# Rebalancing of a fused GAT and layer-norm kernel: adjacency loads in pairs of row blocks, a new split of the compare tiles between two engines, and closing arithmetic moved from the Vector engine to GpSimd

A Trainium2 kernel in raw Bass, reviewed for correctness before it was run.

## The reference

~~~python
import numpy as np
import jax
import jax.numpy as jnp
def _softmax(x, axis=-1):
    return jax.nn.softmax(x, axis=axis)
def _gelu(x):
    return jax.nn.gelu(x, approximate=True)
def _silu(x):
    return jax.nn.silu(x)
def _sigmoid(x):
    return jax.nn.sigmoid(x)
def _layernorm(x, axis=-1, eps=1e-05):
    m = jnp.mean(x, axis=axis, keepdims=True)
    v = jnp.var(x, axis=axis, keepdims=True)
    return (x - m) / jnp.sqrt(v + eps)
def _scatter_add(tgt, idx, src, axis=0):
    return tgt.at[idx].add(src)
def _segment_sum(src, seg, n):
    return jax.ops.segment_sum(src, seg, n)
kernel_name = 'mk_adj_resnorm_d1_adj_r2_20b569'
def setup_inputs(seed: int=0):
    np.random.seed(seed)
    _w = jnp.asarray
    def _rec_inputs():
        import jax
        import jax.numpy as jnp
        _gk = jax.random.key(seed)
        x = 0.0002141 + 1 * jax.random.normal(jax.random.fold_in(_gk, 1), (8192, 128), jnp.float32)
        _a = jax.random.bernoulli(jax.random.fold_in(_gk, 2), 0.000976562, (8192, 8192))
        _a = jnp.logical_or(_a, jnp.swapaxes(_a, -1, -2))
        _a = jnp.logical_or(_a, jnp.eye(8192, dtype=bool))
        adj = _a.astype(jnp.int32)
        return (x, adj)
    x, adj = _rec_inputs()
    def _L0_gnn_setup():
        import jax, jax.numpy as jnp
        import numpy as np
        N, IN_DIM, OUT_DIM, K = (3072, 128, 32, 4)
        NEG_SLOPE = 0.2
        key = jax.random.key(seed)
        k1, k2, k3, k4 = jax.random.split(key, 4)
        h = jax.random.normal(k1, (N, IN_DIM), dtype=jnp.float32)
        adj = jax.random.randint(k2, (N, N), 0, 2, dtype=jnp.int32)
        W = jax.random.normal(k3, (OUT_DIM * K, IN_DIM), dtype=jnp.float32) * (1.414 / np.sqrt(IN_DIM))
        a = jax.random.normal(k4, (K, 2 * OUT_DIM), dtype=jnp.float32) * (1.414 / np.sqrt(OUT_DIM))
        return {'h': h, 'adj': adj, 'W': W, 'a': a}
    _L0_gnn_all = _L0_gnn_setup()
    _L0_gnn_in = {k: v for k, v in _L0_gnn_all.items() if k in ('W', 'a')}
    del _L0_gnn_all
    return {'x': x, 'adj': adj, 'L0_gnn_W': _L0_gnn_in['W'], 'L0_gnn_a': _L0_gnn_in['a']}
def reference(x, adj, L0_gnn_W, L0_gnn_a):
    import jax
    import jax.numpy as jnp
    def _L0_gnn_ref(h, adj, W, a):
        import jax, jax.numpy as jnp
        import numpy as np
        N, IN_DIM, OUT_DIM, K = (3072, 128, 32, 4)
        NEG_SLOPE = 0.2
        n = h.shape[0]
        Wh = (h @ W.T).reshape(n, K, OUT_DIM).transpose(1, 0, 2)
        a1 = a[:, :OUT_DIM]
        a2 = a[:, OUT_DIM:]
        score_src = jnp.einsum('knd,kd->kn', Wh, a1)[:, :, None]
        score_dst = jnp.einsum('knd,kd->kn', Wh, a2)[:, None, :]
        e = jax.nn.leaky_relu(score_src + score_dst, NEG_SLOPE)
        e = jnp.where((adj == 0)[None, :, :], -jnp.inf, e)
        alpha = jax.nn.softmax(e, axis=-1)
        alpha = jnp.nan_to_num(alpha, nan=0.0)
        h_prime = jnp.einsum('kij,kjd->kid', alpha, Wh)
        return h_prime.transpose(1, 0, 2).reshape(n, K * OUT_DIM)
    x = _layernorm(x + _L0_gnn_ref(x, adj, L0_gnn_W, L0_gnn_a), axis=-1)
    return x
_drawn_inputs = setup_inputs
def setup_inputs(seed=0):
    import zlib
    import numpy as np
    out = dict(_drawn_inputs(seed))
    spreads = {}
    factors = {}
    for name, (base, spread) in spreads.items():
        noise = np.random.default_rng([zlib.crc32(name.encode()), seed]).standard_normal(out[name].shape)
        drawn = base * np.exp(spread * noise) if base else spread * noise
        out[name] = jnp.asarray(drawn.astype(out[name].dtype))
    for name, factor in factors.items():
        out[name] = (out[name] * factor).astype(out[name].dtype)
    return out
~~~

## The kernel before

This version passed the check below.

~~~python
from contextlib import ExitStack
import concourse.bass as bass
from concourse import mybir
def gat_layernorm(nc, x, adj, W, a, out):
    fp32, bf16, fp16, i32 = mybir.dt.float32, mybir.dt.bfloat16, mybir.dt.float16, mybir.dt.int32
    u8, i8, fp8 = mybir.dt.uint8, mybir.dt.int8, mybir.dt.float8e4
    ALU = mybir.AluOpType
    ACT = mybir.ActivationFunctionType
    AX = mybir.AxisListType
    P = 128
    N, D_IN = x.shape
    HEADS, D_OUT = a.shape[0], a.shape[1] // 2
    D_ALL = HEADS * D_OUT
    SLOPE, EPS = 0.2, 1e-5
    STEEP = 2.0 ** 40
    EXPONENT_BITS = 0x7F800000
    TINY = 1e-37
    U, E = 2, 2
    IB = U * E
    ROWS = IB * P
    GROUPS = N // ROWS
    JB = N // P
    PAIRS = JB // E
    QUADS = PAIRS // U
    XT = N // ROWS
    CP = 8
    NC = 2
    CHUNK = CP * E * P
    EDGE_UNITS = (1, 2, 3, 4)
    CQ = CP // U
    RINGS = HEADS // 2
    NS = 3
    PLACES = QUADS + NS
    MIDDLE = PLACES // 2
    NL = 2
    NT = 3
    AHEAD = 2
    WORDS = ROWS * E // 4 * U
    HC = D_OUT + 1
    BP, FP = 2, 2
    LOW = 2.0 ** 11
    BC, FC = BP * HC, FP * HC
    CH = BC + FC
    CHUNKS = IB * HEADS
    SUMS_OF = 2 * CHUNKS
    PER_BANK = 512 // BC
    BANKS = -(-SUMS_OF // PER_BANK)
    USED = PER_BANK * BC
    BANKS_G = -(-CHUNKS // PER_BANK)
    assert BANKS == 5
    assert BC == FC
    PC = D_ALL + 2 * HEADS
    TJ = 512 // (HEADS * HC)
    UNITS = -(-JB // TJ)
    NU = 3
    NX = 4
    def tiles(t):
        n_act = 3 if t % 4 == 1 else 2
        every = [(u, e) for u in range(U) for e in range(E)]
        return every[:n_act], every[n_act:]
    EARLY = 4
    assert RINGS == U
    FIRST = [(q, r, u, e) for q in range(QUADS) for r in range(RINGS) for u in range(U) for e in range(E)]
    early_pool = FIRST[:30]
    early_act = {m: FIRST[30 + n] for n, m in enumerate(range(EARLY, UNITS, 2))}
    rest_first = FIRST[len(early_pool) + len(early_act):]
    PER_PAIR = -(-len(rest_first) // (PAIRS - 1))
    def first_tiles(t):
        own = rest_first[t * PER_PAIR:(t + 1) * PER_PAIR]
        return own[0::2], own[1::2]
    ctx = ExitStack()
    with ctx:
        def sb(name, shape, dt):
            return ctx.enter_context(nc.sbuf_tensor(name, shape, dt))
        def sem(name):
            return ctx.enter_context(nc.semaphore(name))
        G_words = sb("G", [P, JB, HEADS * BC], fp16)
        G = G_words[:, :, :].rearrange("p j (h s c) -> p j h s c", h=HEADS, s=BP)
        F = sb("F", [P, JB, HEADS, FP, HC], fp16)
        s_two = sb("s_two", [P, 2, RINGS, 2, ROWS], fp32)
        edge = sb("edge", [P, NC, IB, CHUNK], i8)
        kept = sb("kept", [P, RINGS, PLACES + NS, WORDS], i32)
        rest = sb("rest", [P, NL, 2, WORDS], i32)
        y = sb("y", [P, IB, D_IN], fp32)
        edge16 = edge[:, :, :, :].bitcast(bf16)
        kept_u8, kept_f8 = (kept[:, :, :, :].bitcast(dt).rearrange("p r n (u i e) -> p r n u i e", u=U, e=E) for dt in (u8, fp8))
        rest_f8 = rest[:, :, :, :].bitcast(fp8).rearrange("p n s (u i e) -> p n s u i e", u=U, e=E)
        S_words = rest[:, :, :, :].rearrange("p n s w -> p (n s w)").bitcast(fp32)
        w_sb, identf, proj = S_words[:, 0:D_IN], S_words[:, D_IN:D_IN + P], S_words[:, D_IN + P:D_IN + P + PC]
        a_blk = sb("a_blk", [P, 2 * HEADS], fp32)
        identb = sb("identb", [P, P], bf16)
        zeros = sb("zeros", [P, 2], bf16)
        a_col = sb("a_col", [P, 2], fp32)
        sd = sb("sd", [P, 2, JB, HEADS], fp32)
        d_steep, ratio = sd[:, 0], sd[:, 1]
        x_sb = kept[:, :, :, :].rearrange("p r n w -> p (r n w)")[:, 0:XT * IB * D_IN].bitcast(fp32).rearrange("p (t b f) -> p t b f", t=XT, b=IB)
        Bv, Fv = (s_two[:, 1, r, 0, 0:JB * HEADS].rearrange("p (j h) -> p j h", h=HEADS) for r in range(2))
        d_part = sb("d_part", [P, HEADS], fp32)
        d_max = sb("d_max", [P, HEADS], fp32)
        wh_part = kept[:, 1, 0, 0:2 * XT].bitcast(fp32)
        wh_big = sb("wh_big", [P, 2], fp32)
        sigma = sb("sigma", [P, 2], fp32)
        late = sb("late", [P, max(2 * CHUNKS * HC, NX * ROWS + 2 * P)], fp32)
        xT = late[:, 0:NX * ROWS].rearrange("p (n r) -> p n r", n=NX)
        zs = late[:, 0:JB * HEADS].rearrange("p (j h) -> p j h", h=HEADS)
        left = late[:, JB * HEADS:JB * HEADS + NU * TJ * HEADS * HC].rearrange("p (n j h c) -> p n j h c", n=NU, h=HEADS, c=HC)
        s_rows = late[:, NX * ROWS:NX * ROWS + 2 * P].rearrange("p (n r) -> p n r", n=2)
        FIRST_AT = JB * HEADS + NU * TJ * HEADS * HC
        s_first = (y[:, :, :].rearrange("p b f -> p (b f)"), late[:, FIRST_AT:FIRST_AT + ROWS])
        sum_G, sum_F = (late[:, n * CHUNKS * HC:(n + 1) * CHUNKS * HC].rearrange("p (k c) -> p k c", c=HC) for n in range(2))
        rden = sb("rden", [P, IB, HEADS], fp32)
        stats = sb("stats", [P, IB, 6], fp32)
        mv = sb("mv", [P, IB, 2], fp32)
        rstd = sb("rstd", [P, IB], fp32)
        eps_t = sb("eps_t", [P, 1], fp32)
        shift = sb("shift", [P, IB], fp32)
        half_t = sb("half_t", [P, IB], fp32)
        minus_mean = sb("minus_mean", [P, IB], fp32)
        Wh = G_words[:, :, :].bitcast(fp32)[:, :, 0:HEADS * HC].rearrange("p j (h c) -> p j h c", h=HEADS)
        bank = [ctx.enter_context(nc.psum_tensor(f"bank{n}", [P, 512], fp32)) for n in range(8)]
        acc, pre, tr = bank[0:BANKS], bank[0:2 * NU], bank[2 * NU:8]
        edge_bank = [bank[6], bank[7], bank[5]]
        wide_G, wide_F = ([pre[2 * n + k][:, 0:TJ * HEADS * HC].rearrange("p (j h c) -> p j h c", h=HEADS, c=HC)
                           for n in range(NU)] for k in range(2))
        edgeT16 = [t[:, 0:WORDS].bitcast(bf16) for t in edge_bank]
        edgeT = [t[:, 0:WORDS].bitcast(i32).unsqueeze(1).to_broadcast([P, 2, WORDS]) for t in edge_bank]
        sT = nc.dram_tensor("sT_scratch", [HEADS, N], fp32, kind="Internal").ap()
        x_v = x.rearrange("(t u p e) f -> t p u e f", u=U, p=P, e=E)
        o_v = out.rearrange("(t u p e) f -> t p u e f", u=U, p=P, e=E)
        adj_v = adj.rearrange("(g u p e) (c n) -> g c p u e n", u=U, p=P, e=E, n=CHUNK)
        sT_rows = sT.rearrange("h (n j p) -> n j h p", n=2, p=P)
        def blocks(t):
            return t.rearrange("p (u e) f -> p u e f", u=U)
        consts_set = sem("consts_set")
        w_loaded = sem("w_loaded")
        a_set = sem("a_set")
        x_loaded = [sem(f"x_loaded{n}") for n in range(XT)]
        xT_psum = sem("xT_psum")
        xT_copied = sem("xT_copied")
        wT_psum = sem("wT_psum")
        proj_set = sem("proj_set")
        wh_psum = sem("wh_psum")
        wh_copied = sem("wh_copied")
        sT_psum = sem("sT_psum")
        s_copied = sem("s_copied")
        s_stored = sem("s_stored")
        two_loaded = [sem(f"two_loaded{n}") for n in range(2)]
        first_loaded = sem("first_loaded")
        d_part_set = sem("d_part_set")
        d_max_set = sem("d_max_set")
        args_set = sem("args_set")
        d_set = sem("d_set")
        exps_set = sem("exps_set")
        wide_set = sem("wide_set")
        G0_set = sem("G0_set")
        F0_set = sem("F0_set")
        left_set = sem("left_set")
        G1_set = sem("G1_set")
        f_set = sem("f_set")
        edge_loaded = [sem(f"edge_loaded{n}") for n in range(NC)]
        transposed = sem("transposed")
        act_compared = sem("act_compared")
        pool_compared = sem("pool_compared")
        step_set = sem("step_set")
        step_done = sem("step_done")
        rest_set = sem("rest_set")
        rest_done = sem("rest_done")
        acc_done = sem("acc_done")
        acc_taken = sem("acc_taken")
        res_loaded = sem("res_loaded")
        var_set = sem("var_set")
        small_taken = sem("small_taken")
        low_set = sem("low_set")
        top_set = sem("top_set")
        rden_set = sem("rden_set")
        sum_set = sem("sum_set")
        rstd_set = sem("rstd_set")
        shift_set = sem("shift_set")
        y_set = sem("y_set")
        stored = sem("stored")
        dve_chain = sem("dve_chain")
        def place_of(n):
            return n // PER_BANK, n % PER_BANK * BC
        def sums_in(b):
            return min(PER_BANK, SUMS_OF - b * PER_BANK)
        def pair_no(g, t):
            return g * PAIRS + t
        def quad_and_ring(k):
            return k // RINGS, k % RINGS
        def unit(m):
            return slice(m * TJ, min(m * TJ + TJ, JB))
        def places(q):
            n = q % PLACES
            return n + (NS if n >= MIDDLE else 0), MIDDLE + q % NS
        def both(q, n):
            a, b = places(n)[0], places(q)[1]
            return slice(min(a, b), max(a, b) + 1, abs(b - a)), a < b
        block = ctx.enter_context(nc.Block())
        LEAD = 4
        CLOSING = (7, 9, 17, 19)
        FINISH, DEVIATION, SCALED = 12, 28, 31
        STORE, RESIDUAL, S_PAIRS = 8, 14, (12, 16)
        def done(n):
            return n + LEAD
        @block.sync
        def _(sync):
            sync.sem_inc(stored, 16 * LEAD)
            sync.dma_start(w_sb, W[:, :]).then_inc(w_loaded, 16)
            for side in range(2):
                sync.dma_start(a_col[:, side:side + 1], a[:, side * D_OUT:(side + 1) * D_OUT].rearrange("h (c o) -> h c o", o=1)
                               ).then_inc(w_loaded, 16)
            for t in range(XT):
                sync.dma_start(blocks(x_sb[:, t]), x_v[t]).then_inc(x_loaded[t], 16)
            def load_first(r):
                sync.dma_start(s_first[r], sT[2 * r + 1, 0:ROWS].unsqueeze(0).to_broadcast([P, ROWS])).then_inc(first_loaded, 16)
            def load_two(g, r):
                n = min(2, GROUPS - g)
                to = s_two[:, g % 2, r, 0:n].rearrange("p g i -> p (g i)")
                sync.dma_start(to, sT[2 * r + g % 2, g * ROWS:(g + n) * ROWS].unsqueeze(0).to_broadcast([P, n * ROWS])
                               ).then_inc(two_loaded[g % 2], 16)
            def store_rows(g):
                sync.wait_ge(y_set, done(g + 1))
                sync.dma_start(o_v[g], blocks(y)).then_inc(stored, 16)
            def load_rows(g):
                if g == 0:
                    sync.wait_ge(rest_done, PAIRS)
                else:
                    sync.wait_ge(stored, 16 * done(g))
                sync.dma_start(blocks(y), x_v[g]).then_inc(res_loaded, 16)
            for n in range(2):
                sync.wait_ge(s_copied, n + 1)
                sync.dma_start(sT_rows[n], s_rows[:, n]).then_inc(s_stored, 16)
            sync.wait_ge(s_stored, 32)
            for r in range(RINGS):
                load_first(r)
            for r in range(RINGS):
                load_two(0, r)
            for g in range(GROUPS):
                for t in range(PAIRS):
                    if t == STORE and g > 1:
                        store_rows(g - 2)
                    if t == RESIDUAL and g > 0:
                        load_rows(g - 1)
                    if t in S_PAIRS and g + 1 < GROUPS:
                        if g == 0:
                            sync.wait_ge(wide_set, UNITS)
                            sync.wait_ge(G1_set, UNITS)
                        sync.wait_ge(rest_done, pair_no(g, 0) + 1)
                        load_two(g + 1, S_PAIRS.index(t))
            store_rows(GROUPS - 2)
            load_rows(GROUPS - 1)
            store_rows(GROUPS - 1)
            sync.wait_ge(stored, 16 * done(GROUPS))
        @block.gpsimd
        def _(pool):
            nc.gpsimd.memset(a_blk[:, :], 0.0)
            nc.gpsimd.memset(zeros[:, :], 0.0)
            nc.gpsimd.memset(eps_t[:, :], EPS)
            nc.gpsimd.memset(half_t[:, :], -0.5)
            nc.gpsimd.memset(Wh[:, :, :, D_OUT], 1.0)
            nc.gpsimd.memset(identb[:, :], 0.0)
            nc.gpsimd.memset(identf, 0.0).then_inc(consts_set, 1)
            pool.wait_ge(consts_set, 1)
            nc.gpsimd.affine_select(out=identb[:, :], in_=identb[:, :], compare_op=ALU.not_equal, fill=1.0,
                                    base=0, pattern=[[-1, P]], channel_multiplier=1).then_inc(consts_set, 1)
            nc.gpsimd.affine_select(out=identf, in_=identf, compare_op=ALU.not_equal, fill=1.0,
                                    base=0, pattern=[[-1, P]], channel_multiplier=1).then_inc(consts_set, 1)
            def load_edges(c, b):
                if c >= NC and b == 0:
                    pool.wait_ge(transposed, (c - NC + 1) * CQ)
                nc.gpsimd.dma_start(edge[:, c % NC, b], adj_v[c // (PAIRS // CP), c % (PAIRS // CP), :, b // E, b % E]
                                    ).then_inc(edge_loaded[c % NC], 16)
            def compare(out, scores, j, h):
                return nc.gpsimd.tensor_scalar(out, scores, STEEP, d_steep[:, j, h:h + 1], ALU.mult, ALU.add)
            def compare_first(q, r, u, e):
                return compare(kept_u8[:, r, places(q)[0], u, :, e], s_first[r], q * IB + u * E + e, 2 * r + 1)
            def per_row(v, width):
                return v.rearrange("p b h -> p (b h)").unsqueeze(2).to_broadcast([P, CHUNKS, width])
            def close(g, part):
                if part == 0:
                    pool.wait_ge(acc_taken, done((g + 2) * BANKS))
                    nc.gpsimd.tensor_tensor(sum_F, sum_F, per_row(ratio[:, g * IB:(g + 1) * IB, :], HC), ALU.mult).then_inc(low_set, 1)
                elif part == 1:
                    pool.wait_ge(low_set, g + 1)
                    nc.gpsimd.tensor_tensor(sum_G, sum_G, sum_F, ALU.add).then_inc(top_set, 1)
                elif part == 2:
                    pool.wait_ge(rden_set, g + 1)
                    nc.gpsimd.tensor_tensor(sum_G[:, :, 0:D_OUT], sum_G[:, :, 0:D_OUT],
                                            per_row(rden[:, :, :], D_OUT), ALU.mult).then_inc(sum_set, 1)
                else:
                    pool.wait_ge(sum_set, 2 * g + 1)
                    pool.wait_ge(res_loaded, 16 * g + 16)
                    rows_y = y[:, :, :].rearrange("p b (h c) -> p (b h) c", h=HEADS)
                    nc.gpsimd.tensor_tensor(rows_y, rows_y, sum_G[:, :, 0:D_OUT], ALU.add).then_inc(sum_set, 1)
            def inverse_deviation(g):
                pool.wait_ge(var_set, done(g + 1))
                nc.gpsimd.tensor_tensor(rstd[:, :], mv[:, :, 1], half_t[:, :], ALU.pow).then_inc(rstd_set, 1)
                pool.wait_ge(rstd_set, g + 1)
                nc.gpsimd.tensor_tensor(shift[:, :], minus_mean[:, :], rstd[:, :], ALU.mult).then_inc(shift_set, 1)
            pool.wait_ge(x_loaded[XT - 1], 16)
            for c in range(NC):
                for b in range(IB):
                    load_edges(c, b)
            pool.wait_ge(d_part_set, 1)
            nc.gpsimd.partition_all_reduce(d_max[:, :], d_part[:, :], P, bass.bass_isa.ReduceOp.max).then_inc(d_max_set, 1)
            pool.wait_ge(d_part_set, 2)
            nc.gpsimd.partition_all_reduce(wh_big[:, 1:2], wh_big[:, 0:1], P, bass.bass_isa.ReduceOp.max).then_inc(d_max_set, 1)
            pool.wait_ge(d_set, 1)
            pool.wait_ge(first_loaded, 32)
            for tile in early_pool:
                compare_first(*tile)
            for g in range(GROUPS):
                h = g % 2
                pool.wait_ge(two_loaded[h], 32 * (g // 2 + 1))
                for t in range(PAIRS):
                    k = pair_no(g, t)
                    q, r = quad_and_ring(k)
                    if q >= NS:
                        pool.wait_ge(step_done, k - RINGS * NS + 1)
                        pool.wait_ge(rest_set, k - RINGS * NS + 1)
                    if g == 0:
                        for tile in first_tiles(t)[1]:
                            compare_first(*tile)
                    for u, e in tiles(t)[1]:
                        if g + 1 < GROUPS:
                            two, in_order = both(q, q + QUADS)
                            last = compare(kept_u8[:, r, two, u, :, e], s_two[:, h, r, ::-1] if in_order else s_two[:, h, r], t // RINGS * IB + u * E + e, 2 * r + h)
                        else:
                            last = compare(kept_u8[:, r, places(q)[1], u, :, e], s_two[:, h, r, 0], t // RINGS * IB + u * E + e, 2 * r + h)
                    last.then_inc(pool_compared, 1)
                    if t % CP in EDGE_UNITS and NC <= k // CP + 1 < GROUPS * PAIRS // CP:
                        load_edges(k // CP + 1, EDGE_UNITS.index(t % CP))
                    if t in CLOSING and g > 0:
                        close(g - 1, CLOSING.index(t))
                    if t == DEVIATION and g > 0:
                        inverse_deviation(g - 1)
            inverse_deviation(GROUPS - 1)
        @block.scalar
        def _(act):
            act.sem_inc(y_set, LEAD)
            act.wait_ge(consts_set, 1)
            nc.scalar.activation(sigma[:, 0:1], eps_t[:, :], ACT.Exp)
            def copy_x(t):
                act.wait_ge(xT_psum, t + 1)
                if t >= NX:
                    act.wait_ge(wh_psum, t - NX + 1)
                nc.scalar.copy(xT[:, t % NX], tr[t % 2][:, :]).then_inc(xT_copied, 1)
            for t in range(XT):
                copy_x(t)
                if t == 1:
                    act.wait_ge(wT_psum, 1)
                    nc.scalar.copy(proj, pre[2 * NU - 1][:, 0:PC]).then_inc(proj_set, 1)
            act.wait_ge(args_set, 1)
            nc.scalar.activation(Fv[:, :, :], Bv[:, :, :], ACT.Exp, scale=SLOPE).then_inc(exps_set, 1)
            act.wait_ge(exps_set, 1)
            nc.scalar.activation(Bv[:, :, :], Bv[:, :, :], ACT.Exp).then_inc(exps_set, 1)
            for n in range(2):
                act.wait_ge(sT_psum, n + 1)
                nc.scalar.copy(s_rows[:, n], tr[n][:, 0:P]).then_inc(s_copied, 1)
            def second_part(m):
                act.wait_ge(left_set, m + 1)
                blk = unit(m)
                nc.scalar.activation(G[:, blk, :, 1, :], left[:, m % NU, 0:blk.stop - blk.start], ACT.Copy, scale=LOW).then_inc(G1_set, 1)
            def compare(out, scores, j, h):
                return nc.scalar.activation(out, scores, ACT.Sigmoid, scale=STEEP, bias=d_steep[:, j, h:h + 1])
            def compare_first(q, r, u, e):
                return compare(kept_u8[:, r, places(q)[0], u, :, e], s_first[r], q * IB + u * E + e, 2 * r + 1)
            for m in range(UNITS):
                if m == EARLY:
                    act.wait_ge(args_set, 2)
                    act.wait_ge(d_set, 1)
                    nc.scalar.activation(ratio, zs, ACT.Exp)
                    act.wait_ge(first_loaded, 32)
                if m in early_act:
                    compare_first(*early_act[m])
                act.wait_ge(wide_set, m + 1)
                blk = unit(m)
                n = blk.stop - blk.start
                nc.scalar.copy(G[:, blk, :, 0, :], wide_G[m % NU][:, 0:n]).then_inc(G0_set, 1)
                nc.scalar.copy(F[:, blk, :, 0, :], wide_F[m % NU][:, 0:n]).then_inc(F0_set, 1)
                if m > 0:
                    second_part(m - 1)
            second_part(UNITS - 1)
            def normalise(g):
                act.wait_ge(shift_set, g + 1)
                for b in range(IB):
                    last = nc.scalar.activation(y[:, b], y[:, b], ACT.Identity, scale=rstd[:, b:b + 1],
                                                bias=shift[:, b:b + 1])
                last.then_inc(y_set, 1)
            def group(g):
                h = g % 2
                act.wait_ge(two_loaded[h], 32 * (g // 2 + 1))
                for t in range(PAIRS):
                    k = pair_no(g, t)
                    q, r = quad_and_ring(k)
                    if q >= NS:
                        act.wait_ge(step_done, k - RINGS * NS + 1)
                        act.wait_ge(rest_set, k - RINGS * NS + 1)
                    if g == 0:
                        for tile in first_tiles(t)[0]:
                            compare_first(*tile)
                    for u, e in tiles(t)[0]:
                        if g + 1 < GROUPS:
                            two, in_order = both(q, q + QUADS)
                            last = compare(kept_u8[:, r, two, u, :, e], s_two[:, h, r, ::-1] if in_order else s_two[:, h, r], t // RINGS * IB + u * E + e, 2 * r + h)
                        else:
                            last = compare(kept_u8[:, r, places(q)[1], u, :, e], s_two[:, h, r, 0], t // RINGS * IB + u * E + e, 2 * r + h)
                    last.then_inc(act_compared, 1)
                    if t == SCALED and g > 0:
                        normalise(g - 1)
            for g in range(GROUPS):
                group(g)
            normalise(GROUPS - 1)
        @block.vector
        def _(dve):
            links = [0]
            def link(ins):
                links[0] += 1
                ins.then_inc(dve_chain, 1)
                return links[0]
            dve.sem_inc(var_set, LEAD)
            dve.sem_inc(acc_taken, BANKS + LEAD)
            dve.wait_ge(consts_set, 1)
            dve.wait_ge(w_loaded, 48)
            for h in range(HEADS):
                rows = slice(h * D_OUT, (h + 1) * D_OUT)
                last = nc.vector.tensor_copy(a_blk[rows, :].rearrange("p (s h) -> p s h", s=2)[:, :, h], a_col[rows, :])
            last.then_inc(a_set, 1)
            for t in range(XT):
                dve.wait_ge(wh_psum, t + 1)
                for half in range(2):
                    src = pre[2 * (t % NU) + half][:, 0:2 * PC].rearrange("p (b c) -> p b c", b=2)
                    nc.vector.tensor_copy(Wh[:, t * IB + 2 * half:t * IB + 2 * half + 2, :, 0:D_OUT],
                                          src[:, :, 0:D_ALL].rearrange("p b (h c) -> p b h c", h=HEADS))
                    nc.vector.tensor_reduce(wh_part[:, 2 * t + half:2 * t + half + 1], src[:, :, 0:D_ALL], AX.XY,
                                            ALU.max, apply_absolute_value=True)
                    last = nc.vector.tensor_copy(sd[:, :, t * IB + 2 * half:t * IB + 2 * half + 2, :],
                                                 src[:, :, D_ALL:PC].rearrange("p b (s h) -> p s b h", s=2))
                last.then_inc(wh_copied, 1)
            dve.wait_ge(wh_copied, XT)
            s_c, d_c = sd[:, 0], sd[:, 1]
            dve.wait_ge(dve_chain, link(nc.vector.tensor_reduce(wh_big[:, 0:1], wh_part, AX.X, ALU.max)))
            nc.vector.tensor_reduce(d_part[:, :], d_c.rearrange("p j h -> p h j"), AX.X, ALU.max).then_inc(d_part_set, 1)
            nc.vector.tensor_scalar(wh_big[:, 0:1], wh_big[:, 0:1], 1.0, None, ALU.max).then_inc(d_part_set, 1)
            dve.wait_ge(d_max_set, 1)
            D_b = d_max[:, :].unsqueeze(1).to_broadcast([P, JB, HEADS])
            nc.vector.tensor_tensor(Bv[:, :, :], d_c, D_b, ALU.subtract).then_inc(args_set, 1)
            dve.wait_ge(dve_chain, link(nc.vector.tensor_tensor(zs, s_c, D_b, ALU.add)))
            nc.vector.tensor_scalar(zs, zs, SLOPE - 1.0, 0.0, ALU.mult, ALU.min).then_inc(args_set, 1)
            dve.wait_ge(d_max_set, 2)
            dve.wait_ge(dve_chain, link(nc.vector.tensor_scalar(
                sigma[:, 0:1].bitcast(i32), wh_big[:, 1:2].bitcast(i32), EXPONENT_BITS, None, ALU.bitwise_and)))
            dve.wait_ge(dve_chain, link(nc.vector.tensor_scalar(sigma[:, 1:2], sigma[:, 0:1], 2.0 ** -14, None, ALU.mult)))
            dve.wait_ge(dve_chain, link(nc.vector.reciprocal(sigma[:, 0:1], sigma[:, 1:2])))
            dve.wait_ge(exps_set, 1)
            dve.wait_ge(dve_chain, link(nc.vector.tensor_scalar(Fv[:, :, :], Fv[:, :, :], sigma[:, 0:1], None, ALU.mult)))
            dve.wait_ge(exps_set, 2)
            dve.wait_ge(dve_chain, link(nc.vector.tensor_scalar(Bv[:, :, :], Bv[:, :, :], sigma[:, 0:1], None, ALU.mult)))
            def weigh(m):
                blk = unit(m)
                n = blk.stop - blk.start
                for v, to, freed in ((Bv, wide_G, G0_set), (Fv, wide_F, F0_set)):
                    if m >= NU:
                        dve.wait_ge(freed, m - NU + 1)
                        dve.wait_ge(left_set if freed is G0_set else f_set, m - NU + 1)
                    last = nc.vector.tensor_tensor(to[m % NU][:, 0:n], Wh[:, blk],
                                                   v[:, blk, :].unsqueeze(3).to_broadcast([P, n, HEADS, HC]), ALU.mult)
                last.then_inc(wide_set, 1)
            def leave(m):
                blk = unit(m)
                n = blk.stop - blk.start
                dve.wait_ge(G0_set, m + 1)
                if m >= NU:
                    dve.wait_ge(G1_set, m - NU + 1)
                nc.vector.tensor_tensor(left[:, m % NU, 0:n], wide_G[m % NU][:, 0:n], G[:, blk, :, 0, :],
                                        ALU.subtract).then_inc(left_set, 1)
                dve.wait_ge(F0_set, m + 1)
                nc.vector.tensor_tensor(F[:, blk, :, 1, :], wide_F[m % NU][:, 0:n], F[:, blk, :, 0, :],
                                        ALU.subtract).then_inc(f_set, 1)
            for m in range(UNITS):
                weigh(m)
                if m > 0:
                    leave(m - 1)
                if m == 1:
                    dve.wait_ge(sT_psum, 2)
                    nc.vector.tensor_scalar(d_steep, d_c, STEEP, None, ALU.mult).then_inc(d_set, 1)
            leave(UNITS - 1)
            def take_step(k):
                q, r = quad_and_ring(k)
                dve.wait_ge(transposed, q + 1)
                dve.wait_ge(act_compared, k + 1)
                dve.wait_ge(pool_compared, k + 1)
                nc.vector.tensor_tensor(kept[:, r, both(q, q)[0]], edgeT[q % NT], kept[:, r, both(q, q)[0]], ALU.bitwise_and
                                        ).then_inc(step_set, 1)
            def take_rest(k):
                q, r = quad_and_ring(k)
                dve.wait_ge(step_set, k + 1)
                if k >= NL:
                    dve.wait_ge(rest_done, k - NL + 1)
                nc.vector.tensor_tensor(rest[:, k % NL], kept[:, r, both(q, q)[0]], edgeT[q % NT], ALU.bitwise_xor
                                        ).then_inc(rest_set, 1)
            def take_sums(g, b):
                dve.wait_ge(acc_done, g * BANKS + b + 1)
                first, end = b * PER_BANK, b * PER_BANK + sums_in(b)
                unit_of = acc[b][:, 0:(end - first) * BC].rearrange("p (k s c) -> p k s c", s=BP, c=HC)
                n_G = max(0, min(end, CHUNKS) - first)
                if end > CHUNKS:
                    at = first + n_G - CHUNKS
                    last = nc.vector.tensor_reduce(sum_F[:, at:end - CHUNKS], unit_of[:, n_G:].rearrange("p k s c -> p k c s"), AX.X, ALU.add)
                if n_G > 0:
                    nc.vector.tensor_scalar(sum_G[:, first:first + n_G], unit_of[:, 0:n_G, 1], 1.0 / LOW, None, ALU.mult).then_inc(small_taken, 1)
                    dve.wait_ge(small_taken, g * BANKS_G + b + 1)
                    last = nc.vector.tensor_tensor(sum_G[:, first:first + n_G], unit_of[:, 0:n_G, 0], sum_G[:, first:first + n_G], ALU.add)
                last.then_inc(acc_taken, 1)
            CHAIN0, CHAIN_STEP = links[0], 3
            def finish(g):
                got = [0]
                def then(ins):
                    got[0] += 1
                    ins.then_inc(dve_chain, 1)
                def wait_last():
                    dve.wait_ge(dve_chain, CHAIN0 + g * CHAIN_STEP + got[0])
                dve.wait_ge(top_set, g + 1)
                then(nc.vector.tensor_scalar(rden[:, :, :], sum_G[:, :, D_OUT].rearrange("p (b h) -> p b h", h=HEADS),
                                             TINY, None, ALU.max))
                wait_last()
                nc.vector.reciprocal(rden[:, :, :], rden[:, :, :]).then_inc(rden_set, 1)
                for _ in range(4):
                    yield
                dve.wait_ge(sum_set, 2 * g + 2)
                for b in range(IB):
                    last = nc.vector.bn_stats(stats[:, b], y[:, b])
                then(last)
                wait_last()
                yield
                for b in range(IB):
                    last = nc.vector.bn_aggr(mv[:, b], stats[:, b])
                then(last)
                wait_last()
                nc.vector.tensor_scalar(mv[:, :, 1], mv[:, :, 1], EPS, None, ALU.add)
                nc.vector.tensor_scalar(minus_mean[:, :], mv[:, :, 0], -1.0, None, ALU.mult).then_inc(var_set, 1)
                assert got[0] == CHAIN_STEP
            def per_row(v, width):
                return v.rearrange("p b h -> p (b h)").unsqueeze(2).to_broadcast([P, CHUNKS, width])
            for g in range(GROUPS):
                closing = iter(()) if g == 0 else finish(g - 1)
                for t in range(0, PAIRS, RINGS):
                    k = pair_no(g, t)
                    if t == 0 and g > 0:
                        take_sums(g - 1, 0)
                        take_sums(g - 1, 1)
                    for r in range(RINGS):
                        take_step(k + r)
                    if t == 0 and g > 0:
                        for b in range(2, BANKS):
                            take_sums(g - 1, b)
                    for r in range(RINGS):
                        take_rest(k + r)
                    if t >= FINISH:
                        next(closing, None)
                for _ in closing:
                    pass
            g = GROUPS - 1
            for b in range(BANKS):
                take_sums(g, b)
            dve.wait_ge(acc_taken, done((g + 2) * BANKS))
            nc.vector.tensor_tensor(sum_F, sum_F, per_row(ratio[:, g * IB:(g + 1) * IB, :], HC), ALU.mult).then_inc(low_set, 1)
            dve.wait_ge(low_set, g + 1)
            nc.vector.tensor_tensor(sum_G, sum_G, sum_F, ALU.add).then_inc(top_set, 1)
            closing = finish(g)
            next(closing)
            dve.wait_ge(rden_set, g + 1)
            nc.vector.tensor_tensor(sum_G[:, :, 0:D_OUT], sum_G[:, :, 0:D_OUT], per_row(rden[:, :, :], D_OUT), ALU.mult).then_inc(sum_set, 1)
            dve.wait_ge(sum_set, 2 * g + 1)
            dve.wait_ge(res_loaded, 16 * g + 16)
            rows_y = y[:, :, :].rearrange("p b (h c) -> p (b h) c", h=HEADS)
            nc.vector.tensor_tensor(rows_y, rows_y, sum_G[:, :, 0:D_OUT], ALU.add).then_inc(sum_set, 1)
            for _ in closing:
                pass
        @block.tensor
        def _(pe):
            pe.wait_ge(consts_set, 3)
            def transpose_x(t):
                pe.wait_ge(x_loaded[t], 16)
                if t > 1:
                    pe.wait_ge(xT_copied, t - 1)
                for b in range(IB):
                    last = nc.tensor.transpose(tr[t % 2][:, b * P:(b + 1) * P], x_sb[:, t, b], identf)
                last.then_inc(xT_psum, 1)
            def project(t):
                pe.wait_ge(xT_copied, t + 1)
                if t >= NU:
                    pe.wait_ge(wh_copied, t - NU + 1)
                for b in range(IB):
                    last = nc.tensor.matmul(pre[2 * (t % NU) + b // 2][:, (b % 2) * PC:(b % 2 + 1) * PC],
                                            xT[:, t % NX, b * P:(b + 1) * P], proj, start=True, stop=True)
                last.then_inc(wh_psum, 1)
            transpose_x(0)
            transpose_x(1)
            pe.wait_ge(a_set, 1)
            pe.wait_ge(w_loaded, 48)
            nc.tensor.transpose(pre[2 * NU - 1][:, 0:P], w_sb, identf)
            nc.tensor.matmul(pre[2 * NU - 1][:, P:PC], w_sb, a_blk[:, :], start=True, stop=True).then_inc(wT_psum, 1)
            pe.wait_ge(proj_set, 1)
            for t in range(XT):
                project(t)
                if t + 2 < XT:
                    transpose_x(t + 2)
            pe.wait_ge(wh_copied, XT)
            pe.wait_ge(xT_copied, XT)
            for n in range(2):
                nc.tensor.transpose(tr[n][:, 0:P], sd[:, 0, n * JB // 2:(n + 1) * JB // 2, :].rearrange("p j h -> p (j h)"), identf
                                    ).then_inc(sT_psum, 1)
            def transpose_edges(q):
                c = q // CQ
                if q % CQ == 0:
                    pe.wait_ge(edge_loaded[c % NC], 16 * IB * (c // NC + 1))
                if q >= NT:
                    pe.wait_ge(rest_set, RINGS * (q - NT + 1))
                for u in range(U):
                    at = (q % CQ * U + u) * P
                    for b in range(IB):
                        last = nc.tensor.transpose(edgeT16[q % NT][:, (u * IB + b) * P:(u * IB + b + 1) * P],
                                                   edge16[:, c % NC, b, at:at + P], identb[:, :])
                last.then_inc(transposed, 1)
            def add_quad(t, matrices, values, first, opened):
                q, r = quad_and_ring(t)
                for b in range(IB):
                    for n, matrix in enumerate(matrices):
                        h = RINGS * r + n
                        k, col = place_of(first + b * HEADS + h)
                        opened(k)
                        for u in range(U):
                            for e in range(E):
                                last = nc.tensor.matmul(acc[k][:, col:col + BC],
                                                        matrix[:, u, b * P:(b + 1) * P, e],
                                                        values[:, q * IB + u * E + e, h].rearrange("p s c -> p (s c)"),
                                                        start=False, stop=False, skip_group_check=True)
                return last
            def open_bank(g, k):
                pe.wait_ge(acc_taken, done(g * BANKS + k + 1))
                nc.tensor.matmul(acc[k][:, USED:USED + 2], identb[:, :], zeros[:, :], start=True, stop=False,
                                 skip_group_check=True)
            def close_bank(k):
                nc.tensor.matmul(acc[k][:, USED:USED + 2], identb[:, :], zeros[:, :], start=False, stop=True,
                                 skip_group_check=True).then_inc(acc_done, 1)
            def two_heads(g, q):
                older, newer = places(q)
                kept_first = both(q, q)[1]
                two = [(newer, int(kept_first)), (older, int(not kept_first))]
                return two if g % 2 == 0 else two[::-1]
            def group(g):
                now_open = set()
                def opened(b):
                    if b not in now_open:
                        now_open.add(b)
                        open_bank(g, b)
                def add_step(t):
                    k = pair_no(g, t)
                    q, r = quad_and_ring(k)
                    pe.wait_ge(step_set, k + 1)
                    add_quad(t, [kept_f8[:, r, place] for place, _ in two_heads(g, q)], G, 0, opened).then_inc(step_done, 1)
                def add_rest(t):
                    k = pair_no(g, t)
                    q, r = quad_and_ring(k)
                    pe.wait_ge(rest_set, k + 1)
                    add_quad(t, [rest_f8[:, k % NL, side] for _, side in two_heads(g, q)], F, CHUNKS, opened).then_inc(rest_done, 1)
                for t in range(0, PAIRS, RINGS):
                    q = pair_no(g, t) // RINGS
                    if q + AHEAD < GROUPS * QUADS:
                        transpose_edges(q + AHEAD)
                    for r in range(RINGS):
                        add_step(t + r)
                    if t + RINGS == PAIRS:
                        for b in range(CHUNKS // PER_BANK):
                            close_bank(b)
                    for r in range(RINGS):
                        add_rest(t + r)
                for b in range(CHUNKS // PER_BANK, BANKS):
                    close_bank(b)
            pe.wait_ge(s_copied, 2)
            for q in range(AHEAD):
                transpose_edges(q)
            pe.wait_ge(G1_set, UNITS)
            pe.wait_ge(f_set, UNITS)
            for g in range(GROUPS):
                group(g)
_INS = ["x", "adj", "L0_gnn_W", "L0_gnn_a"]
def kernel(**inputs):
    import numpy as np
    import concourse.bacc as bacc
    from concourse.bass_utils import run_bass_kernel_spmd
    nc = bacc.Bacc("TRN2", target_bir_lowering=False, num_devices=1)
    arrays, args = {}, []
    for name in _INS:
        v = np.ascontiguousarray(inputs[name])
        arrays[f"in_{name}"] = v
        args.append(nc.dram_tensor(f"in_{name}", v.shape, mybir.dt.from_np(v.dtype), kind="ExternalInput").ap())
    shape = inputs["x"].shape
    args.append(nc.dram_tensor("out", shape, mybir.dt.float32, kind="ExternalOutput").ap())
    gat_layernorm(nc, *args)
    r = run_bass_kernel_spmd(nc, [arrays], core_ids=[0])
    return r.results[0]["out"]
~~~

## The change

The change takes work and instruction overhead off the busy engines. Adjacency blocks are fetched with two casting DMAs per chunk instead of four, and fewer compare tiles go to the Scalar engine. For every group but the last, the clamp of the softmax denominator moves from the Vector engine to GpSimd, announced by a new semaphore `den_set`. The addition of epsilon to the variance moves to GpSimd for all groups, just before the power of minus one half.

~~~diff
--- before.py
+++ after.py
@@ -25,9 +25,9 @@
     XT = N // ROWS
     CP = 8
     NC = 2
     CHUNK = CP * E * P
-    EDGE_UNITS = (1, 2, 3, 4)
+    EDGE_UNITS = (1, 3)
     CQ = CP // U
     RINGS = HEADS // 2
     NS = 3
     PLACES = QUADS + NS
@@ -54,9 +54,9 @@
     UNITS = -(-JB // TJ)
     NU = 3
     NX = 4
     def tiles(t):
-        n_act = 3 if t % 4 == 1 else 2
+        n_act = 3 if t % 16 in (1, 5, 11) else 2
         every = [(u, e) for u in range(U) for e in range(E)]
         return every[:n_act], every[n_act:]
     EARLY = 4
     assert RINGS == U
@@ -171,8 +171,9 @@
         var_set = sem("var_set")
         small_taken = sem("small_taken")
         low_set = sem("low_set")
         top_set = sem("top_set")
+        den_set = sem("den_set")
         rden_set = sem("rden_set")
         sum_set = sem("sum_set")
         rstd_set = sem("rstd_set")
         shift_set = sem("shift_set")
@@ -264,12 +265,12 @@
             nc.gpsimd.affine_select(out=identb[:, :], in_=identb[:, :], compare_op=ALU.not_equal, fill=1.0,
                                     base=0, pattern=[[-1, P]], channel_multiplier=1).then_inc(consts_set, 1)
             nc.gpsimd.affine_select(out=identf, in_=identf, compare_op=ALU.not_equal, fill=1.0,
                                     base=0, pattern=[[-1, P]], channel_multiplier=1).then_inc(consts_set, 1)
-            def load_edges(c, b):
-                if c >= NC and b == 0:
+            def load_edges(c, u):
+                if c >= NC and u == 0:
                     pool.wait_ge(transposed, (c - NC + 1) * CQ)
-                nc.gpsimd.dma_start(edge[:, c % NC, b], adj_v[c // (PAIRS // CP), c % (PAIRS // CP), :, b // E, b % E]
+                nc.gpsimd.dma_start(edge[:, c % NC, u * E:(u + 1) * E], adj_v[c // (PAIRS // CP), c % (PAIRS // CP), :, u]
                                     ).then_inc(edge_loaded[c % NC], 16)
             def compare(out, scores, j, h):
                 return nc.gpsimd.tensor_scalar(out, scores, STEEP, d_steep[:, j, h:h + 1], ALU.mult, ALU.add)
             def compare_first(q, r, u, e):
@@ -282,8 +283,11 @@
                     nc.gpsimd.tensor_tensor(sum_F, sum_F, per_row(ratio[:, g * IB:(g + 1) * IB, :], HC), ALU.mult).then_inc(low_set, 1)
                 elif part == 1:
                     pool.wait_ge(low_set, g + 1)
                     nc.gpsimd.tensor_tensor(sum_G, sum_G, sum_F, ALU.add).then_inc(top_set, 1)
+                    pool.wait_ge(top_set, g + 1)
+                    nc.gpsimd.tensor_scalar(rden[:, :, :], sum_G[:, :, D_OUT].rearrange("p (b h) -> p b h", h=HEADS),
+                                            TINY, None, ALU.max).then_inc(den_set, 1)
                 elif part == 2:
                     pool.wait_ge(rden_set, g + 1)
                     nc.gpsimd.tensor_tensor(sum_G[:, :, 0:D_OUT], sum_G[:, :, 0:D_OUT],
                                             per_row(rden[:, :, :], D_OUT), ALU.mult).then_inc(sum_set, 1)
@@ -293,15 +297,17 @@
                     rows_y = y[:, :, :].rearrange("p b (h c) -> p (b h) c", h=HEADS)
                     nc.gpsimd.tensor_tensor(rows_y, rows_y, sum_G[:, :, 0:D_OUT], ALU.add).then_inc(sum_set, 1)
             def inverse_deviation(g):
                 pool.wait_ge(var_set, done(g + 1))
-                nc.gpsimd.tensor_tensor(rstd[:, :], mv[:, :, 1], half_t[:, :], ALU.pow).then_inc(rstd_set, 1)
-                pool.wait_ge(rstd_set, g + 1)
+                nc.gpsimd.tensor_scalar(rstd[:, :], mv[:, :, 1], EPS, None, ALU.add).then_inc(rstd_set, 1)
+                pool.wait_ge(rstd_set, 2 * g + 1)
+                nc.gpsimd.tensor_tensor(rstd[:, :], rstd[:, :], half_t[:, :], ALU.pow).then_inc(rstd_set, 1)
+                pool.wait_ge(rstd_set, 2 * g + 2)
                 nc.gpsimd.tensor_tensor(shift[:, :], minus_mean[:, :], rstd[:, :], ALU.mult).then_inc(shift_set, 1)
             pool.wait_ge(x_loaded[XT - 1], 16)
             for c in range(NC):
-                for b in range(IB):
-                    load_edges(c, b)
+                for u in range(U):
+                    load_edges(c, u)
             pool.wait_ge(d_part_set, 1)
             nc.gpsimd.partition_all_reduce(d_max[:, :], d_part[:, :], P, bass.bass_isa.ReduceOp.max).then_inc(d_max_set, 1)
             pool.wait_ge(d_part_set, 2)
             nc.gpsimd.partition_all_reduce(wh_big[:, 1:2], wh_big[:, 0:1], P, bass.bass_isa.ReduceOp.max).then_inc(d_max_set, 1)
@@ -511,20 +517,23 @@
                     nc.vector.tensor_scalar(sum_G[:, first:first + n_G], unit_of[:, 0:n_G, 1], 1.0 / LOW, None, ALU.mult).then_inc(small_taken, 1)
                     dve.wait_ge(small_taken, g * BANKS_G + b + 1)
                     last = nc.vector.tensor_tensor(sum_G[:, first:first + n_G], unit_of[:, 0:n_G, 0], sum_G[:, first:first + n_G], ALU.add)
                 last.then_inc(acc_taken, 1)
-            CHAIN0, CHAIN_STEP = links[0], 3
+            CHAIN0, CHAIN_STEP = links[0], 2
             def finish(g):
                 got = [0]
                 def then(ins):
                     got[0] += 1
                     ins.then_inc(dve_chain, 1)
                 def wait_last():
                     dve.wait_ge(dve_chain, CHAIN0 + g * CHAIN_STEP + got[0])
-                dve.wait_ge(top_set, g + 1)
-                then(nc.vector.tensor_scalar(rden[:, :, :], sum_G[:, :, D_OUT].rearrange("p (b h) -> p b h", h=HEADS),
-                                             TINY, None, ALU.max))
-                wait_last()
+                if g + 1 == GROUPS:
+                    dve.wait_ge(top_set, g + 1)
+                    then(nc.vector.tensor_scalar(rden[:, :, :], sum_G[:, :, D_OUT].rearrange("p (b h) -> p b h", h=HEADS),
+                                                 TINY, None, ALU.max))
+                    wait_last()
+                else:
+                    dve.wait_ge(den_set, g + 1)
                 nc.vector.reciprocal(rden[:, :, :], rden[:, :, :]).then_inc(rden_set, 1)
                 for _ in range(4):
                     yield
                 dve.wait_ge(sum_set, 2 * g + 2)
@@ -536,11 +545,10 @@
                 for b in range(IB):
                     last = nc.vector.bn_aggr(mv[:, b], stats[:, b])
                 then(last)
                 wait_last()
-                nc.vector.tensor_scalar(mv[:, :, 1], mv[:, :, 1], EPS, None, ALU.add)
                 nc.vector.tensor_scalar(minus_mean[:, :], mv[:, :, 0], -1.0, None, ALU.mult).then_inc(var_set, 1)
-                assert got[0] == CHAIN_STEP
+                assert got[0] == CHAIN_STEP + (g + 1 == GROUPS)
             def per_row(v, width):
                 return v.rearrange("p b h -> p (b h)").unsqueeze(2).to_broadcast([P, CHUNKS, width])
             for g in range(GROUPS):
                 closing = iter(()) if g == 0 else finish(g - 1)
@@ -613,9 +621,9 @@
                                     ).then_inc(sT_psum, 1)
             def transpose_edges(q):
                 c = q // CQ
                 if q % CQ == 0:
-                    pe.wait_ge(edge_loaded[c % NC], 16 * IB * (c // NC + 1))
+                    pe.wait_ge(edge_loaded[c % NC], 16 * U * (c // NC + 1))
                 if q >= NT:
                     pe.wait_ge(rest_set, RINGS * (q - NT + 1))
                 for u in range(U):
                     at = (q % CQ * U + u) * P
~~~

## The check

The check is the build for the chip, then a run in the instruction-level simulator with its race detector on. The run must end, and the outputs must be finite and agree with the reference within bounds. The ways it can end:

A. it passes
B. a data race: two accesses to the same memory (SBUF, PSUM or DRAM) that nothing orders, a PSUM bank conflict among them
C. a semaphore race: a wait that different increments can meet, or an increment or clear that is not ordered with a wait and can change what the wait sees
D. deadlock or hang: instructions wait on each other for ever, whether the build finds the cycle, the simulator stops, or the run times out
E. NaN or inf turns up in an output or on the way
F. wrong values: finite, but they differ from the reference by more than the check allows
G. a read of memory that was never written or still holds another tile's data, or an access out of bounds
H. the build refuses the kernel: no space, an operand or instruction that the hardware rules do not allow, or a check of the builder such as low-precision accumulation
I. the chip stops the program with an error

## The review, before the run

Constants: GROUPS=16, PAIRS=32, QUADS=16, U=E=2, IB=4, CP=8, CQ=4, NC=2, NS=3, BANKS=5.

**rden, the riskiest hand-over.** For groups 0..14 GpSimd now writes it and Vector inverts it in place.
- RAW on `sum_G`: `pool.wait_ge(top_set, g + 1)` stands between the add and the clamp.
- RAW on `rden`: Vector takes `dve.wait_ge(den_set, g + 1)`, and GpSimd part 2 waits for `rden_set`.
- WAR on `rden`: GpSimd's previous read is its own part 2, whose `sum_set` it waits for in part 3 before the next clamp.
- WAR on `sum_G`: the next `take_sums` follows the `den_set` and `sum_set` waits in Vector's order.
- Group 15 keeps the clamp on Vector. The read of `rden` in close(14) precedes the `sum_set` value 30 that `finish(14)` awaited.

**top_set has two incrementers.** GpSimd adds 15 and Vector adds the sixteenth. Before that, Vector has waited for `den_set` 15, which GpSimd raises only after its own `top_set` 15 wait. No wait can therefore be met by the wrong increment. Each later `den_set` increment follows `rden_set`, hence Vector's earlier wait.

**dve_chain.** An ordinary `finish` now makes two links (`bn_stats`, `bn_aggr`), and the last makes three. The base is `CHAIN0 + g * 2`, so group 15 waits for CHAIN0+31, +32 and +33. No finish follows it. The assert `CHAIN_STEP + (g + 1 == GROUPS)` gives 2 or 3, as counted.

**mv, rstd, shift.**
- `var_set` sits on the `minus_mean` instruction, issued after `wait_last()` on `bn_aggr`, so GpSimd reads finished statistics.
- `rstd_set` rises twice per group, the waits are 2g+1 and 2g+2, and nothing else waits on it.
- Overwriting `rstd` is ordered after ACT's `normalise(g-1)` through `y_set`, `stored`, `res_loaded`, `sum_set` and `var_set`.
- Overwriting `mv` in group 15 is ordered after GpSimd's read for group 14 through `shift_set`, `y_set`, the store and `res_loaded`.
- Epsilon is added exactly once, and `mv[:, :, 1]` has no other reader.

**Deadlock.** Vector reaches the `den_set` wait at t=12, after steps 12 and 13. Those needed `pool_compared` for pair 13, so GpSimd has already passed its t=9 close. GpSimd's t=17 wait for `rden_set` needs only Vector's t=12 work. The t=20 wait for `sum_set` follows GpSimd's t=19, and t=28 follows t=22. No cycle appears.

**Edge loads.**
- `adj_v[g, c, :, u]` is [P, 2, 2048], and so is `edge[:, c % NC, u * E:(u + 1) * E]`. The block order b = u·E+e is kept.
- Each chunk adds 2·16 = 32, and the transpose waits for `16 * U * (c // NC + 1)`. Each semaphore ends at 1024.
- Unit 0 at t%8=1 waits for `transposed`. Unit 1 at t%8=3 follows in the same queue.
- Chunk c+2 starts only after chunk c is transposed, so increments of two chunks cannot mix.
- The int32 to int8 cast stays on GpSimd, where the Trainium skill's DMA page places casting DMAs. A DMA has 256 row runs instead of 128, with the same total per chunk.

**Compare split.** `n_act` is 2 or 3, so neither list is empty and `last` is always bound. Both engines take the same `step_done` and `rest_set` waits before reusing a place. That covers a byte that changes writer, which already happened under the old pattern. After the AND with a 0/1 adjacency byte, either engine's nonzero value gives the same bit. `first_tiles` is unchanged: 42+3t tiles are ready at pair t, and 4t+4 are needed.

**Build.** One more semaphore and no new SBUF are needed. `ALU.max` and `ALU.add` with an immediate and `None` on `nc.gpsimd.tensor_scalar` are new for this engine here. Operands are SBUF fp32 with small strides. This and the three-dimensional casting DMA are what remain to the builder.

The least trusted place is the `top_set`/`den_set`/`rden_set` triangle with its exception for the last group, and its counts close.

A 89%, B 3%, C 2%, D 1%, E 0.5%, F 1.5%, G 0.5%, H 2%, I 0.5%.

Forecast: A.

## The result

The version passed the check. It also gave the right result on a Trainium2 chip.

## Which parts matter

Each of these was run through the same check:

- the change without its part at lines 268 to 286 (from `def load_edges(c, b):`) of the kernel before: produced NaN or inf ("NonfiniteError: kept has 8528 nan elements, 52.05078125%")
- the change without its part at lines 297 to 303 (from `nc.gpsimd.tensor_tensor(rstd[:, :], mv[:, :, 1], half_t[:, :], ALU.pow`) of the kernel before: was refused by the build ("IndexError: slice (Some(4), Some(6), None) for dimension 2 is out of range [0, 4] for [128, 2, 4, 2048] /   line 707, in kernel: gat_layernorm(nc, *args) /   line 255, in gat_layernorm: @block.gpsimd")
- the change without its part at lines 515 to 526 (from `CHAIN0, CHAIN_STEP = links[0], 3`) of the kernel before: was refused by the build ("AssertionError:  /   line 706, in kernel: gat_layernorm(nc, *args) /   line 420, in gat_layernorm: @block.vector")

## Why

The version holds because each count that changed was changed at both ends, and each new hand-over has its own wait.

**Edge loads.** `edge[:, c % NC, u * E:(u + 1) * E]` takes [P, 2, 2048], the shape of `adj_v[..., :, u]`, and keeps the order b = u·E+e. Two DMAs per chunk give 32, which is what `16 * U * (c // NC + 1)` asks for each chunk of a slot.

Two of the runs with a part left out land here.
- With the old `load_edges(c, b)` under the new callers, only blocks 0 and 1 of a chunk are written. The semaphore still reaches 32, so the transpose goes ahead and reads blocks 2 and 3 unwritten. The run ended with "kept has 8528 nan elements".
- With the old start-up loop over IB, the new function gets 2 as `u`. That is slice 4:6 of a dimension of 4, and the build refused it.

Had the wait kept `16 * IB`, PE would stand at quad 0 asking for 64 with 32 delivered. Pool, in code order, meets its first `step_done` wait at pair 6, before its load of chunk 2, so no further increment would come (not run).

**The denominator.** For groups 0 to 14, GpSimd writes `sum_G`, waits `pool.wait_ge(top_set, g + 1)`, clamps into `rden` and raises `den_set`. In these groups Vector inverts only after `dve.wait_ge(den_set, g + 1)`, and part 2 of the close waits for `rden_set`. The next clamp comes after part 3, whose `sum_set` wait covers the last read of `rden`.

Dropping the `top_set` wait would leave no wait between the read of column D_OUT and the add that wrote it (not run).

Vector also increments `top_set`, but only for group 15. By then it has waited for `den_set` 15, which follows GpSimd's fifteenth wait on `top_set`.

**The chain count.** An ordinary `finish` has two links and the last has three. The bases are `CHAIN0 + g * 2`, so group 15 waits for CHAIN0+31, +32 and +33.

In the run without that part, every `finish` made three links with CHAIN_STEP 3. The new assert `CHAIN_STEP + (g + 1 == GROUPS)` then wanted four in group 15, and the build stopped there. A step of 3 with only two links would have made group 1 wait for CHAIN0+4 when only three links existed; the assert catches that too (not run).

**Epsilon.** Vector no longer adds it. `inverse_deviation` adds it once per group, and the call after the loop covers group 15. `rstd_set` rises twice per group, so the waits became 2g+1 and 2g+2. Left at g+1, the wait before `shift` would be met in each group, group 0 included, by increments made before that group's `pow` had finished (not run).

**Progress.** Vector meets `den_set` at t=12, after step 13 of that group. That step needed Pool's compares for pair 13, which follow Pool's close at t=9. Pool's wait for `rden_set` at t=17 needs nothing of Vector later than t=12.

**Not settled.** The first run removed the `den_set` increment as well, but the NaN came in group 0, before any wait on `den_set`. The second removed the epsilon part too, but the build stopped first. No run therefore tests either alone. They rest on the code and on the pass with the race detector on. Epsilon is 1e-5, so if the variance is near one, omitting it might not show in the values at all (not run). The new compare split was not run separately, and no timing is shown.

## On a chip

The Vector and SBUF pages of the Trainium skill describe a same-engine read that sees stale data, and Vector and GpSimd blocking each other on their shared SBUF port; nothing shown says how far the simulator models either. Here the result states that the chip gave the right values; speed stays open, since nothing is shown for it.

## The review in hindsight

The forecast was right. The step that decided it was counting both ends of every changed semaphore: 32 per chunk against `16 * U`, two or three links against `CHAIN_STEP`, two `rstd_set` increments against 2g+1 and 2g+2. It also placed Vector's t=12 wait after Pool's t=9 close, which rules out a cycle through the `den_set` wait. The three runs fit the shapes and counts it listed, though none of them isolates `den_set`, the place it trusted least.

One sentence is loose: "After the AND with a 0/1 adjacency byte, either engine's nonzero value gives the same bit." The AND keeps only bit 0, so the compared byte must be odd, not merely nonzero; a 2 would vanish. The kernel before already mixed bytes from both engines, so this does not touch the forecast.

## What to carry to other kernels

When one DMA takes the place of several, check the slice it writes, every caller's index range and the awaited count together. A count that still matches while the slice is too small lets the reader run on unwritten memory, as the NaN run shows. When an instruction moves to another engine for all trips but the last, recount each chain with the exception included; a build-time assert on the count, as here, stops a mismatch in that count before any run.
